# A change to a kernel

A Trainium2 kernel in Tile for eight cores. Each change is traced through the code before it is run; then its result is given, and at the end why.

## The inputs

From the reference program:

~~~python
kernel_name = 'mk_macaron_d1_jaxref_r8_b701f2'
~~~

The reference program's inputs, by name, type and shape, before any split over the cores:

~~~text
L0_attn_x: bfloat16 [16, 256, 128]
L0_attn_Wq: bfloat16 [128, 512]
L0_attn_Wkv: bfloat16 [128, 128]
L0_attn_Wo: bfloat16 [512, 128]
L0_attn_norm_w: bfloat16 [128]
L0_attn_norm_b: bfloat16 [128]
L0_attn_out_norm_w: bfloat16 [128]
L0_attn_out_norm_b: bfloat16 [128]
L0_ffn_norm1_w: bfloat16 [128]
L0_ffn_norm2_w: bfloat16 [128]
L0_ffn_Wq: bfloat16 [128, 128]
L0_ffn_Wdkv: bfloat16 [64, 128]
L0_ffn_Wuk: bfloat16 [128, 64]
L0_ffn_Wuv: bfloat16 [128, 64]
L0_ffn_Wo: bfloat16 [128, 128]
L0_ffn_ln_g: bfloat16 [64]
L0_ffn_ln_b: bfloat16 [64]
L0_ffn_gate_w: bfloat16 [4, 128]
L0_ffn_gate_b: bfloat16 [4]
L0_ffn_W1: bfloat16 [4, 512, 128]
L0_ffn_b1: bfloat16 [4, 512]
L0_ffn_W2: bfloat16 [4, 128, 512]
L0_ffn_b2: bfloat16 [4, 128]
~~~

## The kernel

This version passes the check below.

~~~python
from contextlib import ExitStack
import numpy as np
import concourse.bass as bass
import concourse.tile as tile
from concourse import mybir
AF = mybir.ActivationFunctionType
OP = mybir.AluOpType
AX = mybir.AxisListType
F32 = mybir.dt.float32
F16 = mybir.dt.float16
BF = mybir.dt.bfloat16
U32 = mybir.dt.uint32
I32 = mybir.dt.int32
P = 128
ALL = [list(range(8))]
def input_shard_spec():
    return {"L0_attn_x": (("core_a", "core_b", "hbm"), None, None)}
def _table():
    ident = np.eye(P, dtype=np.float32)
    perm = np.zeros((P, P), np.float32)
    for j in range(P):
        h, r = divmod(j, 8)
        perm[h * 8 + (r + 4) % 8, j] = -1.0 if r < 4 else 1.0
    freq = 1.0 / 10000.0 ** (np.arange(4, dtype=np.float32) / 4)
    ang = np.arange(256, dtype=np.float32)[None, :] * freq[np.arange(P) % 4][:, None]
    small = np.zeros((P, 16), np.float32)
    for j in range(4):
        small[:, j] = (np.arange(P) // 8 % 4 == j)
    small[:, 4:8] = np.arange(4)
    return np.concatenate([ident, perm, small, np.cos(ang), np.sin(ang)], 1).astype(np.float16)
def kernel(tc, ins, outs):
    nc = tc.nc
    I = ins
    out = outs[0]
    V, S, G, T = nc.vector, nc.scalar, nc.gpsimd, nc.tensor
    tab_d = nc.inline_tensor(_table(), name="c_tab")
    SC8 = float(1.0 / np.sqrt(8.0))
    with ExitStack() as es:
        cp = es.enter_context(tc.sbuf_pool(name="consts", bufs=1))
        wps = [es.enter_context(tc.sbuf_pool(name=f"work{b}", bufs=2)) for b in range(2)]
        eps_ = [es.enter_context(tc.sbuf_pool(name=f"epool{b}", bufs=8)) for b in range(2)]
        psc = es.enter_context(tc.psum_pool(name="psc", bufs=4))
        pgs = [[es.enter_context(tc.psum_pool(name=f"pgen{b}{i}", bufs=1)) for i in range(2)] for b in range(2)]
        def load(eng, name, shape, src, dt=BF):
            t = cp.tile(shape, dt, name=name)
            eng.dma_start(out=t[:], in_=src)
            return t
        outs_ = []
        NR = 160
        xos = {(b, i): cp.tile([P, P], BF, name=f"xo{b}{i}") for b in range(2) for i in range(2)}
        evs = {(b, i): cp.tile([P, 8, P], BF, name=f"every{b}{i}") for b in range(2) for i in range(2)}
        if True:
            S.preload_act_table_set("natural_log_exp_and_others")
            xins = [None, None]
            xins[0] = load(nc.sync, "xin0", [P, 2, P], I["L0_attn_x"][0, :, :].rearrange("(h p) d -> p h d", p=P))
            tab = load(S, "tab", [P, 272], tab_d[:, 0:272], F16)
            lng = load(G, "lng", [64, 1], I["L0_ffn_ln_g"][:].unsqueeze(1))
            wuk_n = load(nc.sync, "wuk_n", [P, 64], I["L0_ffn_Wuk"][:, :])
            wuv_n = load(S, "wuv_n", [P, 64], I["L0_ffn_Wuv"][:, :])
            n1w = load(G, "n1w", [P, 1], I["L0_ffn_norm1_w"][:].unsqueeze(1))
            wq_n = load(nc.sync, "wq_n", [P, P], I["L0_ffn_Wq"][:, :])
            wdkv_n = load(S, "wdkv_n", [64, P], I["L0_ffn_Wdkv"][:, :])
            lnb = load(G, "lnb", [64, 1], I["L0_ffn_ln_b"][:].unsqueeze(1))
            xins[1] = load(nc.sync, "xin1", [P, 2, P], I["L0_attn_x"][1, :, :].rearrange("(h p) d -> p h d", p=P))
            rope = load(nc.sync, "rope", [P, 512], tab_d[:, 272:784], F16)
            wo_n = load(nc.sync, "wo_n", [P, P], I["L0_ffn_Wo"][:, :])
            w1_n = load(nc.sync, "w1_n", [P, 4, 4, P], I["L0_ffn_W1"][:, :, :].rearrange("e (p c) d -> p e c d", p=P))
            w2_n = load(nc.sync, "w2_n", [P, 4, 512], I["L0_ffn_W2"][:, :, :].rearrange("e p h -> p e h"))
            awq = load(nc.sync, "awq", [P, 512], I["L0_attn_Wq"][:, :])
            awkv = load(nc.sync, "awkv", [P, P], I["L0_attn_Wkv"][:, :])
            awo = load(nc.sync, "awo", [P, 4, P], I["L0_attn_Wo"][:, :].rearrange("(p c) d -> p c d", p=P))
            anw = load(nc.sync, "anw", [P, 1], I["L0_attn_norm_w"][:].unsqueeze(1))
            anb = load(nc.sync, "anb", [P, 1], I["L0_attn_norm_b"][:].unsqueeze(1))
            onw = load(nc.sync, "onw", [P, P], I["L0_attn_out_norm_w"][:].unsqueeze(0).to_broadcast((P, P)))
            onb = load(nc.sync, "onb", [P, P], I["L0_attn_out_norm_b"][:].unsqueeze(0).to_broadcast((P, P)))
            n2w = load(G, "n2w", [P, 1], I["L0_ffn_norm2_w"][:].unsqueeze(1))
            gw_n = load(G, "gw_n", [4, P], I["L0_ffn_gate_w"][:, :])
            bb = cp.tile([P, 640], BF, name="bb")
            gb = cp.tile([P, 8], BF, name="gb")
            G.memset(bb[:], 0.0)
            G.memset(gb[:], -3e38)
            G.dma_start(out=gb[:, 0:4], in_=I["L0_ffn_gate_b"][:].unsqueeze(0).to_broadcast((P, 4)))
            G.dma_start(out=bb[0:4, 0:512], in_=I["L0_ffn_b1"][:, :])
            G.dma_start(out=bb[0:4, 512:640], in_=I["L0_ffn_b2"][:, :])
            ident = tab[:, 0:P]
            rall = cp.tile([P, NR], F32, name="rall")
            consts = cp.tile([P, 8], F32, name="consts")
            EPS = {}
            for i, v in enumerate((1e-11, 1e-5, 1e-6, 1e-10)):
                V.memset(consts[:, i:i + 1], v)
                EPS[v] = consts[:, i:i + 1]
            fc = cp.tile([P, 144], F32, name="fc")
            identF = fc[:, 0:P]
            kmask = fc[:, P:P + 4]
            iota4 = fc[:, P + 4:P + 8]
            Vts, V1s, OHs, lTs = [], [], [], []
            for b in range(2):
                t = cp.tile([65, 256], F16, name=f"lT{b}")
                V.memset(t[64:65, :], 1.0)
                lTs.append(t)
                t = cp.tile([P, 2, 16, 9], F16, name=f"vt{b}")
                V.memset(t[:, :, :, 8:9], 1.0)
                Vts.append(t)
                t = cp.tile([P, 2, 65], F16, name=f"v1{b}")
                G.memset(t[:, :, 64:65], 1.0)
                V1s.append(t)
                t = cp.tile([P, 2, P], F16, name=f"oh{b}")
                G.memset(t[:], 0.0)
                OHs.append(t)
            def gen(b, i):
                return pgs[b][i].tile([P, 512], F32, name="gen", tag=f"gen{b}{i}")
            def sc(b):
                return psc.tile([P, 512], F32, name="sc", tag="sc")
            wqT = cp.tile([P, 256], F16, name="wqT")
            wdT = cp.tile([P, 64], F16, name="wdT")
            wk0 = cp.tile([64, 384], F16, name="wk0")
            wkT = cp.tile([65, 384], F16, name="wkT")
            w1T = cp.tile([P, 4, 4, P], F16, name="w1T")
            w2T = cp.tile([P, 4, 4, P], F16, name="w2T")
            woT = cp.tile([P, P], F16, name="woT")
            gwT = cp.tile([P, 8], F32, name="gwT")
            awk2 = cp.tile([P, P], BF, name="awk2")
            n2wf = cp.tile([P, 1], F32, name="n2wf")
            def prep_early():
                ps = sc(1)
                T.matmul(ps[:, 0:256], lhsT=wq_n[:], rhs=tab[:, 0:256], start=True, stop=True)
                T.matmul(ps[:, 256:320], lhsT=wdkv_n[:], rhs=tab[0:64, 0:64], start=True, stop=True)
                V.tensor_scalar(out=wdT[:], in0=ps[:, 256:320], scalar1=n1w[:], scalar2=None, op0=OP.mult)
                V.tensor_scalar(out=wqT[:], in0=ps[:, 0:256], scalar1=n1w[:], scalar2=None, op0=OP.mult)
                yield 2.0
                ps = sc(1)
                T.matmul(ps[0:64, 0:256], lhsT=wuk_n[:], rhs=tab[:, 0:256], start=True, stop=True)
                T.matmul(ps[0:64, 256:384], lhsT=wuv_n[:], rhs=ident, start=True, stop=True)
                V.tensor_scalar(out=wkT[0:64, :], in0=ps[0:64, 0:384], scalar1=lng[:], scalar2=None, op0=OP.mult)
                S.copy(wk0[:], ps[0:64, 0:384])
                ps = gen(1, 1)
                T.matmul(ps[64:65, 0:384], lhsT=lnb[:], rhs=wk0[:], start=True, stop=True)
                V.tensor_copy(wkT[64:65, :], ps[64:65, 0:384])
                V.tensor_copy(fc[:, P:144], tab[:, 256:272])
                V.tensor_copy(fc[:, 0:P], ident)
                yield 7.0
                ps = gen(1, 1)
                T.matmul(ps[:, 0:P], lhsT=wo_n[:], rhs=ident, start=True, stop=True)
                S.copy(woT[:], ps[:, 0:P])
                yield 0.1
                G.memset(gwT[:], 0.0)
                T.matmul(ps[:, 128:132], lhsT=gw_n[:], rhs=tab[0:4, 0:4], start=True, stop=True)
                V.tensor_scalar(out=gwT[:, 0:4], in0=ps[:, 128:132], scalar1=n2w[:], scalar2=None, op0=OP.mult)
                G.tensor_copy(n2wf[:], n2w[:])
                yield 0.1
                for e in range(4):
                    ps = sc(1)
                    for c in range(4):
                        T.matmul(ps[:, c * P:(c + 1) * P], lhsT=w1_n[:, e, c, :], rhs=ident, start=True, stop=True)
                    S.activation(w1T[:, e, :, :].rearrange("p a b -> p (a b)"), ps[:], AF.Copy, scale=n2wf[:])
                    yield 0.5
                for c in range(4):
                    ps = sc(1)
                    for e in range(4):
                        T.matmul(ps[:, e * P:(e + 1) * P], lhsT=w2_n[:, e, c::4], rhs=ident, start=True, stop=True)
                    V.tensor_scalar(out=w2T[:, c, :, :].rearrange("p a b -> p (a b)"), in0=ps[:], scalar1=0.5, scalar2=None, op0=OP.mult)
                    yield 0.5
                G.tensor_scalar(out=bb[0:4, 512:640], in0=bb[0:4, 512:640], scalar1=0.5, scalar2=None, op0=OP.mult)
                G.tensor_copy(awk2[:, 0:64], awkv[:, 0:64])
                G.tensor_copy(awk2[:, 64:128], awkv[:, 0:64])
                yield 0.1
            def stats(b, src, name, tiles=(0, 1)):
                wp = wps[b]
                n = len(tiles)
                st = wp.tile([P, n, 6], F32, name=f"st{tiles}")
                mv = wp.tile([P, n, 2], F32, name=f"mv{name}{tiles}")
                for k, i in enumerate(tiles):
                    V.bn_stats(out=st[:, k, :], in_=src(i))
                for k in range(n):
                    V.bn_aggr(out=mv[:, k, :], in_=st[:, k, :])
                return mv
            def rstd(b, specs, name):
                wp = wps[b]
                n, w = len(specs), specs[0][0].shape[1]
                ln = wp.tile([P, n, w], F32, name=f"ln{n}{w}")
                r = wp.tile([P, n, w], F32, name="r" + name)
                for j, (v, mul, add) in enumerate(specs):
                    S.activation(ln[:, j, :], v, AF.Ln, bias=EPS[add], scale=mul)
                S.activation(r[:], ln[:], AF.Exp, scale=-0.5)
                return r
            def ffn(b, xs, last, safe=False):
                wp = wps[b]
                sfx = "2" if last else "1"
                mv = stats(b, lambda i: xs[i], "x")
                yield 0.8
                r = rstd(b, [(mv[:, :, 1], 1.0 + 1e-6, 1e-11), (mv[:, :, 1], 1.0, 1e-5)], "x")
                yield 0.6
                xn = wp.tile([P, 2, P], F16, name="xn")
                psN = gen(b, 0)
                for i in range(2):
                    V.tensor_scalar(out=xn[:, i, :], in0=xs[i], scalar1=mv[:, i, 0:1], scalar2=r[:, 0, i:i + 1],
                                    op0=OP.subtract, op1=OP.mult)
                    T.matmul(psN[:, i * P:(i + 1) * P], lhsT=xn[:, i, :], rhs=ident, start=True, stop=True)
                xnT = wp.tile([P, 256], F16, name="xnT")
                S.copy(xnT[:], psN[:, 0:256])
                yield 1.0
                psL = gen(b, 1)
                for i in range(2):
                    T.matmul(psL[:, i * 64:(i + 1) * 64], lhsT=xnT[:, i * P:(i + 1) * P], rhs=wdT[:], start=True, stop=True)
                psQ = sc(b)
                T.matmul(psQ[:, 0:256], lhsT=wqT[:, 0:P], rhs=xnT[:], start=True, stop=True)
                T.matmul(psQ[:, 256:512], lhsT=wqT[:, P:256], rhs=xnT[:], start=True, stop=True)
                lmv = stats(b, lambda i: psL[:, i * 64:(i + 1) * 64], "l")
                yield 1.0
                lr = rstd(b, [(lmv[:, :, 1], 1.0, 1e-5)], "l")
                lh = wp.tile([P, 2, 64], F16, name="lh")
                for i in range(2):
                    V.tensor_scalar(out=lh[:, i, :], in0=psL[:, i * 64:(i + 1) * 64], scalar1=lmv[:, i, 0:1],
                                    scalar2=lr[:, 0, i:i + 1], op0=OP.subtract, op1=OP.mult)
                    T.matmul(psN[0:64, 256 + i * P:256 + (i + 1) * P], lhsT=lh[:, i, :], rhs=ident, start=True, stop=True)
                lT = lTs[b]
                S.copy(lT[0:64, :], psN[0:64, 256:512])
                yield 1.2
                psK = sc(b)
                T.matmul(psK[:, 0:256], lhsT=wkT[:, 0:P], rhs=lT[:], start=True, stop=True)
                T.matmul(psK[:, 256:512], lhsT=wkT[:, P:256], rhs=lT[:], start=True, stop=True)
                for i in range(2):
                    T.matmul(psL[:, 128 + i * P:256 + i * P], lhsT=lT[:, i * P:(i + 1) * P], rhs=wkT[:, 256:384], start=True, stop=True)
                rab = wp.tile([P, 2, 512], F16, name="rab")
                qk = wp.tile([P, 2, 256], F16, name="qk")
                qm = wp.tile([P, 4, 256], F16, name="qm")
                yield -2.2
                V.tensor_tensor(out=rab[:, 0, :], in0=psQ[:], in1=rope[:], op=OP.mult)
                yield 0.5
                V.tensor_tensor(out=qk[:, 0, :], in0=rab[:, 0, 0:256], in1=rab[:, 0, 256:512], op=OP.add)
                for j in range(4):
                    V.tensor_scalar(out=qm[:, j, :], in0=qk[:, 0, :], scalar1=kmask[:, j:j + 1], scalar2=None, op0=OP.mult)
                yield 2.0
                V.tensor_tensor(out=rab[:, 1, :], in0=psK[:], in1=rope[:], op=OP.mult)
                V.tensor_tensor(out=qk[:, 1, :], in0=rab[:, 1, 0:256], in1=rab[:, 1, 256:512], op=OP.add)
                vt = Vts[b]
                S.copy(vt[:, :, :, 0:8], psL[:, 128:384].rearrange("p (k h d) -> p k h d", k=2, h=16))
                h = wp.tile([P, 2, P], F32, name="h")
                for i in range(2):
                    G.tensor_scalar(out=h[:, i, :], in0=xs[i], scalar1=mv[:, i, 0:1], scalar2=r[:, 1, i:i + 1],
                                    op0=OP.subtract, op1=OP.mult)
                yield 1.6
                def scores(g, kt, qt):
                    rows = slice(32 * g, 32 * g + 32)
                    psS = sc(b)
                    T.matmul(psS[:].rearrange("p (j q) -> p j q", j=4), lhsT=qk[rows, 1, kt * P:(kt + 1) * P],
                             rhs=qm[rows, :, qt * P:(qt + 1) * P], start=True, stop=True, tile_position=(32 * g, 0))
                    E = eps_[b].tile([P, 4, P], BF, name="E")
                    S.activation(E[:].rearrange("p j q -> p (j q)"), psS[:], AF.Exp, scale=SC8)
                    if kt == qt:
                        G.affine_select(out=E[:], in_=E[:], pattern=[[0, 4], [1, P]], compare_op=OP.is_ge, fill=0.0, base=0,
                                        channel_multiplier=-1)
                    return E
                out_tiles = [None, None]
                kids = []
                if safe:
                    for i in range(2):
                        psO = gen(b, i)
                        for hd in range(16):
                            rows = slice(32 * (hd // 4), 32 * (hd // 4) + 32)
                            psS = sc(b)
                            T.matmul(psS[:, 0:256], lhsT=qm[rows, hd % 4, i * P:(i + 1) * P], rhs=qk[rows, 1, :], start=True, stop=True,
                                     tile_position=(32 * (hd // 4), 0))
                            ET = max_softmax(b, psS, SC8, i)
                            for kt in range(2):
                                T.matmul(psO[:, hd * 9:(hd + 1) * 9], lhsT=ET[:, kt * P:(kt + 1) * P], rhs=vt[:, kt, hd, :],
                                         start=(kt == 0), stop=(kt == 1))
                        yield from moe(b, i, xs[i], h[:, i, :], psO, out_tiles, last, True)
                    return out_tiles
                for i in range(2):
                    psO = None
                    def pv(g, Es):
                        for j in range(4):
                            hd = 4 * g + j
                            o = psO[:, hd * 9:(hd + 1) * 9]
                            for n, (E, kt) in enumerate(Es):
                                T.matmul(o, lhsT=E[:, j, :], rhs=vt[:, kt, hd, :], start=(n == 0), stop=(n == len(Es) - 1))
                    pend = []
                    for g in range(4):
                        Es = [(scores(g, i, i), i)]
                        yield 0.5
                        if i == 1:
                            Es.insert(0, (scores(g, 0, 1), 0))
                            yield 0.5
                        pend.append((g, Es))
                        if psO is None:
                            psO = gen(b, i)
                        if len(pend) > 2:
                            pv(*pend.pop(0))
                    for p_ in pend:
                        pv(*p_)
                    kid = moe(b, i, xs[i], h[:, i, :], psO, out_tiles, last)
                    kids.append(kid)
                    yield ("spawn", kid, 0.9)
                for kid in kids:
                    yield ("wait", kid)
                return out_tiles
            def max_softmax(b, psS, scale, causal):
                wp = wps[b]
                sv = wp.tile([P, 256], F32, name="sv")
                S.activation(sv[:], psS[:, 0:256], AF.Copy, scale=scale)
                if causal is not None:
                    G.affine_select(out=sv[:], in_=sv[:], pattern=[[-1, 256]], compare_op=OP.is_ge, fill=-3e38, base=causal * P,
                                    channel_multiplier=1)
                nm = wp.tile([P, 2], F32, name="nm")
                V.tensor_reduce(out=nm[:, 0:1], in_=sv[:], op=OP.max, axis=AX.X)
                V.tensor_scalar(out=nm[:, 1:2], in0=nm[:, 0:1], scalar1=-1.0, scalar2=None, op0=OP.mult)
                E = wp.tile([P, 256], F16, name="Es")
                S.activation(E[:], sv[:], AF.Exp, bias=nm[:, 1:2])
                psT = sc(b)
                for kt in range(2):
                    T.matmul(psT[:, kt * P:(kt + 1) * P], lhsT=E[:, kt * P:(kt + 1) * P], rhs=ident, start=True, stop=True)
                ET = wp.tile([P, 256], F16, name="ETs")
                V.tensor_copy(ET[:], psT[:, 0:256])
                return ET
            def moe(b, i, x, h, psO, out_tiles, last, safe=False):
                wp = wps[b]
                o4 = psO[:, 0:144].rearrange("p (h d) -> p h d", h=16)
                o = 64 * last + 32 * b + 16 * i
                rs = rall[:, o:o + 16].unsqueeze(2)
                V.reciprocal(out=rs, in_=o4[:, :, 8:9])
                on = wp.tile([P, 16, 8], F16, name=f"on{i}")
                V.tensor_tensor(out=on[:], in0=o4[:, :, 0:8], in1=rs.to_broadcast((P, 16, 8)), op=OP.mult)
                yield 0.8
                T.matmul(psO[:, 144:272], lhsT=on[:].rearrange("p h d -> p (h d)"), rhs=ident, start=True, stop=True)
                oT = wp.tile([P, P], F16, name=f"oT{i}")
                S.copy(oT[:], psO[:, 144:272])
                yield 0.6
                T.matmul(psO[:, 384:512], lhsT=oT[:], rhs=woT[:], start=True, stop=True)
                x1 = wp.tile([P, P], F32, name=f"x1{i}")
                V.tensor_tensor(out=x1[:], in0=psO[:, 384:512], in1=h, op=OP.add)
                yield 0.6
                psX = gen(b, i)
                T.transpose(psX[:, 0:P], x1[:], identF)
                x1T = wp.tile([P, P], F32, name=f"x1T{i}")
                S.copy(x1T[:], psX[:, 0:P])
                sq = wp.tile([P, P], F32, name=f"sq{i}")
                ss = wp.tile([P, 1], F32, name=f"ss{i}")
                V.scalar_tensor_tensor(out=sq[:], in0=x1[:], scalar=1.0, in1=x1[:], op0=OP.mult, op1=OP.mult, accum_out=ss[:])
                r2 = rstd(b, [(ss[:], 1.0 / P, 1e-6)], f"m{i}")[:, 0, :]
                base = wp.tile([P, P], F32, name=f"base{i}")
                G.tensor_scalar(out=base[:], in0=x1[:], scalar1=0.5, scalar2=None, op0=OP.mult)
                G.tensor_tensor(out=base[:], in0=base[:], in1=x, op=OP.add)
                yield 0.9
                T.matmul(psX[:, P:P + 8], lhsT=x1T[:], rhs=gwT[:], start=True, stop=True)
                lg = wp.tile([P, 8], F32, name=f"lg{i}")
                mx = wp.tile([P, 8], F32, name=f"mx{i}")
                ix = wp.tile([P, 8], U32, name=f"ix{i}")
                oh = OHs[b][:, i, :]
                ohr = wp.tile([P, 4], F16, name=f"ohr{i}")
                V.scalar_tensor_tensor(out=lg[:], in0=psX[:, P:P + 8], scalar=r2, in1=gb[:], op0=OP.mult, op1=OP.add)
                V.max(out=mx[:], in_=lg[:])
                V.max_index(out=ix[:], in_max=mx[:], in_values=lg[:])
                V.scalar_tensor_tensor(out=ohr[:], in0=iota4, scalar=ix[:, 0:1], in1=r2.to_broadcast((P, 4)), op0=OP.is_equal, op1=OP.mult)
                V.tensor_scalar(out=oh[:, 0:4], in0=iota4, scalar1=ix[:, 0:1], scalar2=None, op0=OP.is_equal)
                yield 1.3
                xm = wp.tile([P, 4, P], F16, name=f"xm{i}")
                psM = sc(b)
                for e in range(4):
                    T.matmul(psM[:, e * P:(e + 1) * P], lhsT=ohr[:, e:e + 1].to_broadcast((P, P)), rhs=ident, start=True, stop=True)
                V.tensor_tensor(out=xm[:], in0=psM[:].rearrange("p (e t) -> p e t", e=4),
                                in1=x1T[:].unsqueeze(1).to_broadcast((P, 4, P)), op=OP.mult)
                T.matmul(psX[:, 256:384], lhsT=oh, rhs=ident, start=True, stop=True)
                ohT = wp.tile([P, P], F16, name=f"ohT{i}")
                S.copy(ohT[:], psX[:, 256:384])
                yield 1.0
                T.matmul(psX[:, 384:512], lhsT=ohT[:], rhs=bb[:, 512:640], start=True, stop=True)
                V.tensor_tensor(out=base[:], in0=psX[:, 384:512], in1=base[:], op=OP.add)
                hT = wp.tile([P, 4, P], F16, name=f"hT{i}")
                psH = gen(b, i)
                for c in range(4):
                    o = psH[:, c * P:(c + 1) * P]
                    T.matmul(o, lhsT=bb[:, c:512:4], rhs=ohT[:], start=True, stop=False)
                    for e in range(4):
                        T.matmul(o, lhsT=w1T[:, e, c, :], rhs=xm[:, e, :], start=False, stop=(e == 3))
                S.activation(hT[:].rearrange("p a t -> p (a t)"), psH[:], AF.Relu)
                yield 2.6
                psY = gen(b, i)
                for c in range(4):
                    T.matmul(psY[:], lhsT=hT[:, c, :], rhs=w2T[:, c, :, :].rearrange("p e d -> p (e d)"), start=(c == 0), stop=(c == 3))
                xo = xos[b, i] if last else wp.tile([P, P], F32, name=f"xf{i}")
                acc = wp.tile([P, P], F32, name=f"acc{i}")
                for e in range(4):
                    V.scalar_tensor_tensor(out=xo[:] if e == 3 else acc[:], in0=psY[:, e * P:(e + 1) * P], scalar=oh[:, e:e + 1],
                                           in1=base[:] if e == 0 else acc[:], op0=OP.mult, op1=OP.add)
                out_tiles[i] = xo[:]
                yield 2.8
                if last and not safe:
                    outs_.append((b, i, xo))
            def attn_pre(b, i, x, xnT):
                wp = wps[b]
                mv = stats(b, lambda i: x, "a", (i,))
                yield 0.5
                r = rstd(b, [(mv[:, :, 1], 1.0 + 1e-5, 1e-10)], f"a{i}")
                yield 0.5
                xn = wp.tile([P, P], F16, name=f"xa{i}")
                ps = gen(b, i)
                V.tensor_scalar(out=xn[:], in0=x, scalar1=mv[:, 0, 0:1], scalar2=r[:, 0, 0:1], op0=OP.subtract, op1=OP.mult)
                T.matmul(ps[:, 0:P], lhsT=xn[:], rhs=ident, start=True, stop=True)
                V.tensor_scalar(out=xnT[:, i * P:(i + 1) * P], in0=ps[:, 0:P], scalar1=anw[:], scalar2=anb[:], op0=OP.mult, op1=OP.add)
                yield 0.8
            def attn(b, xs, safe=False):
                wp = wps[b]
                xnT = wp.tile([P, 256], F16, name="xnT")
                kids = [attn_pre(b, i, xs[i], xnT) for i in range(2)]
                for kid in kids:
                    yield ("spawn", kid, 0.0)
                for kid in kids:
                    yield ("wait", kid)
                psK = gen(b, 0)
                T.matmul(psK[:, 0:256], lhsT=awk2[:], rhs=xnT[:], start=True, stop=True)
                qT = wp.tile([P, 1024], F16, name="qT")
                kT = wp.tile([P, 256], F16, name="kT")
                S.copy(kT[:], psK[:, 0:256])
                for cc in range(2):
                    psQ = sc(b)
                    for c in range(2):
                        T.matmul(psQ[:, c * 256:(c + 1) * 256], lhsT=awq[:, (cc * 2 + c) * P:(cc * 2 + c + 1) * P], rhs=xnT[:],
                                 start=True, stop=True)
                    if cc == 0:
                        V.tensor_copy(qT[:, 0:512], psQ[:])
                    else:
                        S.copy(qT[:, 512:1024], psQ[:])
                for i in range(2):
                    T.matmul(psK[:, 256 + i * 64:256 + (i + 1) * 64], lhsT=xnT[:, i * P:(i + 1) * P], rhs=awkv[:, 64:128], start=True, stop=True)
                v1 = V1s[b]
                V.tensor_copy(v1[:, :, 0:64], psK[:, 256:384].rearrange("p (k d) -> p k d", k=2))
                xb = wp.tile([P, 2, P], F32, name="xb")
                for i in range(2):
                    G.tensor_tensor(out=xb[:, i, :], in0=xs[i], in1=onb[:], op=OP.add)
                yield 1.5
                on = wp.tile([P, 2, 512], F16, name="aon")
                for hp in range(2):
                    psO = [gen(b, qb) for qb in range(2)]
                    for hd in range(4):
                        c, i = hp * 2 + hd // 2, hd % 2
                        rows = slice(64 * i, 64 * i + 64)
                        if safe:
                            for qb in range(2):
                                psS = sc(b)
                                T.matmul(psS[:, 0:256], lhsT=qT[rows, c * 256 + qb * P:c * 256 + (qb + 1) * P], rhs=kT[rows, :],
                                         start=True, stop=True, tile_position=(64 * i, 0))
                                ET = max_softmax(b, psS, 0.125, None)
                                for kb in range(2):
                                    T.matmul(psO[qb][:, hd * 65:(hd + 1) * 65], lhsT=ET[:, kb * P:(kb + 1) * P], rhs=v1[:, kb, :],
                                             start=(kb == 0), stop=(kb == 1))
                            continue
                        psS = sc(b)
                        for kb in range(2):
                            T.matmul(psS[:, kb * 256:(kb + 1) * 256], lhsT=kT[rows, kb * P:(kb + 1) * P],
                                     rhs=qT[rows, c * 256:(c + 1) * 256], start=True, stop=True, tile_position=(64 * i, 0))
                        E = eps_[b].tile([P, 512], BF, name="E2")
                        S.activation(E[:], psS[:], AF.Exp, scale=0.125)
                        for qb in range(2):
                            for kb in range(2):
                                T.matmul(psO[qb][:, hd * 65:(hd + 1) * 65], lhsT=E[:, kb * 256 + qb * P:kb * 256 + (qb + 1) * P],
                                         rhs=v1[:, kb, :], start=(kb == 0), stop=(kb == 1))
                        yield 0.5
                    for qb in range(2):
                        o4 = psO[qb][:, 0:260].rearrange("p (h d) -> p h d", h=4)
                        o = 128 + 16 * b + 8 * qb + 4 * hp
                        rs = rall[:, o:o + 4].unsqueeze(2)
                        V.reciprocal(out=rs, in_=o4[:, :, 64:65])
                        V.tensor_tensor(out=on[:, qb, hp * 256:(hp + 1) * 256].rearrange("p (h d) -> p h d", h=4), in0=o4[:, :, 0:64],
                                        in1=rs.to_broadcast((P, 4, 64)), op=OP.mult)
                yield 1.2
                res = [None, None]
                kids = [attn_post(b, i, on[:, i, :], xb[:, i, :], res) for i in range(2)]
                for kid in kids:
                    yield ("spawn", kid, 0.0)
                for kid in kids:
                    yield ("wait", kid)
                return res
            def attn_post(b, i, on, xb, res):
                wp = wps[b]
                psT = gen(b, i)
                for c in range(4):
                    T.matmul(psT[:, c * P:(c + 1) * P], lhsT=on[:, c::4], rhs=ident, start=True, stop=True)
                oT = wp.tile([P, 512], F16, name=f"aoT{i}")
                if i == 0:
                    S.copy(oT[:], psT[:])
                else:
                    V.tensor_copy(oT[:], psT[:])
                yield 1.0
                psY = gen(b, i)
                for c in range(4):
                    T.matmul(psY[:, 0:P], lhsT=oT[:, c * P:(c + 1) * P], rhs=awo[:, c, :], start=(c == 0), stop=(c == 3))
                ymv = stats(b, lambda i: psY[:, 0:P], "y", (i,))
                yield 1.2
                yr = rstd(b, [(ymv[:, :, 1], 1.0, 1e-5)], f"y{i}")
                t = wp.tile([P, P], F32, name=f"yt{i}")
                V.scalar_tensor_tensor(out=t[:], in0=psY[:, 0:P], scalar=ymv[:, 0, 0:1], in1=onw[:], op0=OP.subtract, op1=OP.mult)
                xo = wp.tile([P, P], F32, name=f"xa_{i}")
                V.scalar_tensor_tensor(out=xo[:], in0=t[:], scalar=yr[:, 0, 0:1], in1=xb, op0=OP.mult, op1=OP.add)
                res[i] = xo[:]
                yield 0.8
            def gather(every, mine):
                with tc.collective(replica_groups=ALL, shared_outs=[every[:]], sems=1) as cc:
                    (recv,) = cc.sems
                    cc.remote_dma_broadcast_einops(every[:], mine[:], remote_sem=recv, repeat="R p f -> S p R f")
                    cc.wait_inc(recv, 16, acquire=[every[:]])
            def send(b, i, xo):
                every = evs[b, i]
                gather(every, xo)
                nc.sync.dma_start(out=out[:, :, :].rearrange("(r b) (h p) d -> b h p r d", b=2, p=P)[b, i], in_=every[:])
            def stream(b, safe=False):
                xs = [xins[b][:, i, :] for i in range(2)]
                xs = yield from ffn(b, xs, False, safe)
                xs = yield from attn(b, xs, safe)
                xs = yield from ffn(b, xs, True, safe)
            def run(tasks):
                done = {}
                while tasks:
                    ready = [t for t in tasks if t[2] is None or id(t[2]) in done]
                    t = min(ready, key=lambda t: max(t[0], done[id(t[2])][0] if t[2] is not None else 0.0))
                    if t[2] is not None:
                        t[0] = max(t[0], done[id(t[2])][0])
                        t[2] = None
                    try:
                        y = next(t[1])
                    except StopIteration:
                        tasks.remove(t)
                        done[id(t[1])] = (t[0], t[1])
                        continue
                    if isinstance(y, tuple):
                        if y[0] == "spawn":
                            tasks.append([t[0] + y[2], y[1], None])
                        else:
                            t[2] = y[1]
                    else:
                        t[0] += y
            with tc.block(schedule_with_timeline_sim=True):
                run([[0.0, stream(0), None], [0.05, prep_early(), None], [7.0, stream(1), None]])
                okt = cp.tile([P, NR], F32, name="okt")
                cnt = cp.tile([P, 1], F32, name="cnt")
                V.tensor_scalar(out=okt[:], in0=rall[:], scalar1=1e-25, scalar2=None, op0=OP.is_gt)
                V.scalar_tensor_tensor(out=okt[:], in0=rall[:], scalar=1e25, in1=okt[:], op0=OP.is_lt, op1=OP.mult, accum_out=cnt[:])
        cnts = cp.tile([P, 8, 1], F32, name="cnts")
        gather(cnts, cnt)
        for o_ in outs_:
            send(*o_)
        tot = cp.tile([P, 2], F32, name="tot")
        bad = cp.tile([1, 1], I32, name="bad")
        V.memset(tot[:, 1:2], 1.0)
        V.reduce_sum(out=tot[:, 0:1], in_=cnts[:, :, 0], axis=AX.X)
        psF = sc(0)
        T.matmul(psF[0:1, 0:1], lhsT=tot[:, 0:1], rhs=tot[:, 1:2], start=True, stop=True)
        V.tensor_scalar(out=bad[:], in0=psF[0:1, 0:1], scalar1=8 * NR * P - 0.5, scalar2=None, op0=OP.is_lt)
        flag = nc.values_load(bad[0:1, 0:1], min_val=0, max_val=1,
                              skip_runtime_bounds_check_because="a comparison's result is 0 or 1")
        with tc.If(flag != 0, preferred_fallthrough_block=False):
            for b in range(2):
                run([[0.0, stream(b, True), None]])
            for o_ in outs_:
                send(*o_)
~~~

## The check

Each version is built for the chip and then run in the instruction-level simulator with its race detector on. The run must end, and the outputs must be finite and agree with the reference within bounds. A version can fail by a data race, a semaphore race, a deadlock, NaN or inf, wrong values, a read of memory that it has not written, or a refusal by the build. The simulator fills memory that was never written with NaN and refuses most reads of bytes that still belong to an earlier tile. Tile gives a tile its slot at its first write; tiles of one tag take their slots in the order in which the code first writes them, while other ready work may be reordered; a deadlock over slots is found when the kernel is built.

## Change 1, to the kernel above

~~~diff
--- before.py
+++ after.py
@@ -138,7 +138,7 @@
                 V.tensor_copy(wkT[64:65, :], ps[64:65, 0:384])
                 V.tensor_copy(fc[:, P:144], tab[:, 256:272])
                 V.tensor_copy(fc[:, 0:P], ident)
-                yield 7.0
+                yield 11.0
                 ps = gen(1, 1)
                 T.matmul(ps[:, 0:P], lhsT=wo_n[:], rhs=ident, start=True, stop=True)
                 S.copy(woT[:], ps[:, 0:P])
~~~

### Trace

1. The diff has one hunk. In `prep_early`, `yield 7.0` becomes `yield 11.0`. No operand, shape, semaphore or pool changes. The number feeds `t[0] += y` in `run`, so it moves when the rest of `prep_early` is traced: the writers of `woT`, `gwT`, `n2wf`, `w1T`, `w2T`, the scaling of `bb[0:4, 512:640]`, `awk2`, and the second `gen(1, 1)` tile (tag `gen11`, one slot).

2. What the number means. `run` is ordinary Python executed while the kernel is built. `t = min(ready, ...)` resumes the task with the smallest clock. The yields are therefore not delays on the chip; they fix the order in which instructions enter the trace, and dependencies are derived from that order.

3. Clock of `prep_early`. It starts at 0.05 and traces `wqT` and `wdT`; after 2.0 it stands at 2.05 and traces `wkT`, `fc`. Previously it then stood at 9.05; now it stands at 13.05. The `woT` matmul and copy come at 13.05, `gwT` and `n2wf` at 13.15, `w1T` e=0..3 at 13.25, 13.75, 14.25, 14.75, `w2T` c=0..3 at 15.25 to 16.75, and the `bb` scaling and `awk2` at 17.25.

4. Does the early part still precede its readers? Stream 0 runs `ffn` at 0, 0.8, 1.4, 2.4, 3.4, 4.6, then `yield -2.2` returns it to 2.4. It reads `wdT` and `wqT` at 2.4 and `wkT` at 4.6. The writers are at 0.05 and 2.05, untouched by the hunk, so this part holds.

5. Slot `gen11`: does the later allocation collide with stream 1's `psL`? Stream 1 starts at 7.0, then 7.8, 8.4, 9.4, where `psL = gen(b, 1)`. It continues at 10.4, 11.6, back to 9.4, then 9.9 and 11.9, where `S.copy(vt...)` reads `psL` last; it next stands at 13.5. The prep tile is first written at 13.05 and last read at 13.15, after every traced access to `psL`. The two lifetimes follow each other in the trace, so no cycle over the slot arises here.

6. Clock of stream 0 after step 4: 2.4, 2.9, 4.9, 6.5. At 6.5 the loop for i=0 begins: four groups with `yield 0.5` each reach 8.5. Then `yield ("spawn", kid, 0.9)` puts `moe(0, 0)` at 9.4.

7. Does `moe(0, 0)` read `woT` before it is written? The kid traces the reciprocal and `on` at 9.4, then `yield 0.8` gives 10.2; the transpose and `S.copy(oT...)` come at 10.2, and `yield 0.6` gives 10.8. At 10.8 comes `T.matmul(psO[:, 384:512], lhsT=oT[:], rhs=woT[:], start=True, stop=True)`. The prep task is at 13.05 then, so `min` picks the kid. Before the change the writer stood at 9.05, ahead of 10.8.

8. Could another line supply those bytes? `woT` is made by `cp.tile([P, P], F16, name="woT")`, and its only writer is `S.copy(woT[:], ps[:, 0:P])`; no memset touches it. In the trace the matmul has no earlier writer to wait for, and the later copy becomes a write after a read, ordered behind the matmul. Reordering of ready work cannot place it first. The stationary side is fine, but the moving operand is unwritten memory.

9. The other places moved. `gwT` is read at 12.3 (10.8 + 0.6 + 0.9), while its memset is at 13.15: unwritten as well. At 13.6 (12.3 + 1.3) `xm` is made, and at 14.6 `w1T` is read for e=0..3, with e=3 written only at 14.75. Also at 14.6 `bb[:, 512:640]` is read unscaled, since its factor 0.5 comes at 17.25; alone that would bend values. `w2T` is read at 17.2, after 16.75, and `awk2` is needed only in attention later, so those two hold.

10. Weighing. The read of `woT` at 10.8 against its write at 13.05 is fixed by the Python trace order, so it holds on every schedule, and it precedes `gwT`, `w1T` and the unscaled bias. NaN would be the consequence of the same bytes, met after the read itself; the slot order of step 5 gives no deadlock. The forecast is a read of memory never written.

Verdict before the run: it reads memory that it has not written, or goes out of bounds (chance of passing: 3 in 100).

### Result

The version read memory that it had not written, or went out of bounds.

~~~text
concourse.bass_interp.WorkerFailure: Worker process crashed during simulation: 1 (exit code 1), 2 (exit code 1), 3 (exit code 1), 4 (exit code 1), 5 (exit code 1), 6 (exit code 1), 7 (exit code 1), 8 (exit code 1)
Worker 1 raised RuntimeError: Attempt to read data for sbuf tensor woT_215 (id: 56) accessed memory that's uninitialized
(The other workers' errors are in this exception's `raised`, and on stderr.)
~~~

## Trying a fix

Steps 7 and 8 found this: `woT_215` in the message is `woT`, read at 10.8 and written at 13.05. Step 9 lists the same slip for `gwT`, `w1T` e=3 and the `bb` scaling. Every writer must be traced before its reader, with `yield 11.0` kept.

~~~diff
--- before.py
+++ after.py
@@ -139,14 +139,13 @@
                 V.tensor_copy(fc[:, P:144], tab[:, 256:272])
                 V.tensor_copy(fc[:, 0:P], ident)
-                yield 11.0
                 ps = gen(1, 1)
                 T.matmul(ps[:, 0:P], lhsT=wo_n[:], rhs=ident, start=True, stop=True)
                 S.copy(woT[:], ps[:, 0:P])
-                yield 0.1
                 G.memset(gwT[:], 0.0)
                 T.matmul(ps[:, 128:132], lhsT=gw_n[:], rhs=tab[0:4, 0:4], start=True, stop=True)
                 V.tensor_scalar(out=gwT[:, 0:4], in0=ps[:, 128:132], scalar1=n2w[:], scalar2=None, op0=OP.mult)
                 G.tensor_copy(n2wf[:], n2w[:])
-                yield 0.1
+                G.tensor_scalar(out=bb[0:4, 512:640], in0=bb[0:4, 512:640], scalar1=0.5, scalar2=None, op0=OP.mult)
+                yield 11.0
                 for e in range(4):
                     ps = sc(1)
@@ -161,5 +160,4 @@
                     V.tensor_scalar(out=w2T[:, c, :, :].rearrange("p a b -> p (a b)"), in0=ps[:], scalar1=0.5, scalar2=None, op0=OP.mult)
                     yield 0.5
-                G.tensor_scalar(out=bb[0:4, 512:640], in0=bb[0:4, 512:640], scalar1=0.5, scalar2=None, op0=OP.mult)
                 G.tensor_copy(awk2[:, 0:64], awkv[:, 0:64])
                 G.tensor_copy(awk2[:, 64:128], awkv[:, 0:64])
~~~

`woT`, `gwT`, `n2wf` and the `bb` scaling are now traced at 2.05. `w1T` follows at 13.05 to 14.55, before its reader at 14.6, and `w2T` at 15.05 to 16.55, before 17.2. The `gen11` tile now precedes `psL` of stream 1, and its accesses stay together. The main risk is the narrow margin of 0.05 for `w1T`; the `sc` tiles are consumed in their own stages, so a deadlock is unlikely. Chance of passing: 92 in 100.

The patched version passed the check.

The run confirms that the reordered trace passes; the patched version was not run on a chip. The patch cures the fault: every writer now precedes its reader. It gives up part of the delay: `woT`, `gwT`, `n2wf` and the `bb` scaling moved to 2.05, earlier than with `yield 7.0`, and only `w1T`, `w2T` and `awk2` are still traced later than there. Shorter `yield 0.5` steps between the `w1T` writers would widen their margin (not run). Not all `sc` tiles are "consumed in their own stages": `psQ` in `ffn` is read after later yields.

## Why change 1 failed

The deciding order is in the code: dependencies follow the trace order that `run` builds, so a reader traced before its only writer does not wait for that writer. Before the change, `yield 7.0` put the writer at 9.05, ahead of the reader, and so protected the same matmul.

A chip would be harmed too (not run): the program itself orders the matmul ahead of the copy, so it would use whatever bytes lay in SBUF.

The trace in hindsight. The forecast was right, and steps 7 and 8 decided it. The further faults of step 9 recount correctly but were not reached by the message. The patched version has none of them: `gwT` and the `bb` scaling are traced at 2.05, and `w1T` e=3 at 14.55, just ahead of its reader. No run tested these moves one by one. No step rested on left-out lines.

To carry over. When a yield changes in a generator whose clock sets the trace order, add up the clocks of every task and compare each write of a shared tile with its first traced read, since a reader traced first gets no dependency on the writer.
